# A change to a kernel

A Trainium2 kernel in raw Bass. Each change is traced through the code before it is run; then its result is given, and at the end why.

## The inputs

The reference program's inputs, by name, type and shape:

~~~text
x: float32 [6250, 96]
src: int32 [200000]
dst: int32 [200000]
edge_attr_17: float32 [200000, 17]
edge_attr_32: float32 [200000, 32]
L0_gnn_W: float32 [96, 96]
L0_gnn_b: float32 [96]
L1_gnn_mW1: float32 [128, 96]
L1_gnn_mb1: float32 [96]
L1_gnn_mW2: float32 [96, 96]
L1_gnn_mb2: float32 [96]
L1_gnn_gW1: float32 [128, 96]
L1_gnn_gb1: float32 [96]
L1_gnn_gW2: float32 [96, 1]
L1_gnn_gb2: float32 [1]
L1_gnn_uW1: float32 [192, 96]
L1_gnn_ub1: float32 [96]
L1_gnn_uW2: float32 [96, 96]
L1_gnn_ub2: float32 [96]
L1_gnn_ln_g: float32 [96]
L1_gnn_ln_b: float32 [96]
L2_gnn_W1: float32 [96, 17]
L2_gnn_b1: float32 [96]
L2_gnn_W2: float32 [96, 96]
L2_gnn_b2: float32 [96]
L2_gnn_Ws: float32 [96, 96]
L2_gnn_bs: float32 [96]
L2_gnn_Wn: float32 [96, 96]
L2_gnn_bn: float32 [96]
L3_gnn_W_in: float32 [96, 96]
L3_gnn_b_in: float32 [96]
L3_gnn_gcn_W: float32 [3, 96, 96]
L3_gnn_gcn_b: float32 [3, 96]
L3_gnn_W_out: float32 [96, 96]
L3_gnn_b_out: float32 [96]
~~~

## The kernel

This version passes the check below. Parts that the changes do not touch are left out, as marked.

~~~python
import numpy as np
import concourse.bass as bass
from concourse import mybir
from contextlib import ExitStack
F32 = mybir.dt.float32
I32 = mybir.dt.int32
BF16 = mybir.dt.bfloat16
ALU = mybir.AluOpType
ACT = mybir.ActivationFunctionType
AX = mybir.AxisListType
SP, PE, DVE, POOL, ACTE = (mybir.EngineType.SP, mybir.EngineType.PE, mybir.EngineType.DVE,
                           mybir.EngineType.Pool, mybir.EngineType.Activation)
P = 128
N, D, E = 6250, 96, 200000
EA, EB = 32, 17
NB = -(-N // P)
NP = NB * P
# ... lines 18 to 20 left out
COLS = -(-(-(-E // P)) // SC) * SC
# ... lines 22 to 25 left out
G = 4
# ... lines 27 to 33 left out
GB = 7
GS = NB // GB
# ... lines 36 to 38 left out
        self.sem = ctx.enter_context(nc.semaphore(name))
        self.n = 0
def chain(eng, sig, ins):
    ins.then_inc(sig.sem, 1)
    sig.n += 1
    eng.wait_ge(sig.sem, sig.n)
# ... lines 45 to 50 left out
    def turn(i):
        for s in range(GPI):
            for work, *lags in stages:
                places = [place(i, s, lag) for lag in lags]
                if len(places) > 1 and any(places):
                    work(*places)
                elif places[0]:
                    work(*places[0])
# ... lines 59 to 67 left out
def graph_kernel(nc, x_in, src_in, dst_in, e17, e32, w):
    out_h = w["out"]
    top = ExitStack()
    with top:
        def sem(name):
            return Signal(top, nc, name)
        def sbuf(name, shape, dt=F32, ctx=top):
            return ctx.enter_context(nc.sbuf_tensor(name, shape, dt))
# ... lines 76 to 78 left out
        tab_h = nc.dram_tensor("node_rows", (NP, D), F32, kind="Internal").ap()
        tab2_h = nc.dram_tensor("node_rows_wide", (NP, 2 * D), F32, kind="Internal").ap()
        tab_v = tab_h.rearrange("(b p) d -> p b d", p=P)
        tab2_v = tab2_h.rearrange("(b p) d -> p b d", p=P)
        x = sbuf("x", [P, NB, D])
        h = sbuf("h", [P, NB, D])
        accT = sbuf("accT", [D + 1, NP])
# ... lines 86 to 91 left out
        rdeg = sbuf("rdeg", [P, NB])
        dinv = sbuf("dinv", [P, NB])
        iota = sbuf("iota", [P, P])
        ident = sbuf("ident", [P, P])
        s_sum = sbuf("s_sum", [P, NB])
        s_var = sbuf("s_var", [P, NB])
        s_std = sbuf("s_std", [P, NB])
        s_rstd = sbuf("s_rstd", [P, NB])
        w0 = sbuf("w0", [D + 1, D + 1])
# ... lines 101 to 111 left out
        lng = sbuf("lng", [P, D])
        lnb = sbuf("lnb", [P, D])
        w17 = sbuf("w17", [KB, D])
        w2w = sbuf("w2w", [D + 1, D])
        wsT = sbuf("wsT", [D + 1, D])
        bn_row = sbuf("bn_row", [D + 1, D])
        wnT = sbuf("wnT", [D, D])
        winT = sbuf("winT", [D + 1, D])
        gcnT = sbuf("gcnT", [D, 3, D])
        gcnb = sbuf("gcnb", [P, 3, D])
        woutT = sbuf("woutT", [D + 1, D])
        loaded = sem("loaded")
        made = sem("made")
        vec = sem("vec")
# ... lines 126 to 135 left out
        centred = sem("centred")
        squared = sem("squared")
        variance = sem("variance")
        deviated = sem("deviated")
        normed = sem("normed")
        stored = sem("stored")
        turned = sem("turned")
        turned_kept = sem("turned_kept")
        product = sem("product")
        product_kept = sem("product_kept")
# ... lines 146 to 170 left out
        gate_ready = sem("gate_ready")
        gate1 = sem("gate1")
        def dyn(start, n):
            return bass.ds(start, n)
        sort_ctx = ExitStack()
        with sort_ctx:
# ... lines 177 to 219 left out
            PC = T // 4
            assert T % 4 == 0 and PC <= 512
            ps_ctx = sort_ctx.enter_context(nc.psum_tensor("ps_sort", [P, 8, 512], F32))
            ps = ps_ctx
            with nc.Block("sort") as block:
                @block.sync
                def _(sp):
                    sp.wait_ge(vec.sem, 3)
                    for t, a in ((dst_i, dst_in), (src_i, src_in)):
                        lanes = a[0:(P - 1) * COLS].rearrange("(p j) -> p j", j=COLS)
                        last = a[(P - 1) * COLS:E].rearrange("(p j) -> p j", p=1)
                        sp.dma_start(t[0:96, :], lanes[0:96, :]).then_inc(loaded.sem, 16)
                        sp.dma_start(t[96:P - 1, :], lanes[96:P - 1, :]).then_inc(loaded.sem, 16)
                        sp.dma_start(t[P - 1:P, 0:LAST], last).then_inc(loaded.sem, 16)
                        if t is dst_i:
                            sp.dma_start(next_i[0:P - 2, :], lanes[1:P - 1, 0:1], allow_slow_non_contiguous=True).then_inc(loaded.sem, 16)
                            sp.dma_start(next_i[P - 2:P - 1, :], last[:, 0:1]).then_inc(loaded.sem, 16)
                    sp.wait_ge(rest.sem, 2)
                    sp.dma_start(pairs_h[PADDED:ROWS, :], no_pair[:, :]).then_inc(tails.sem, 16)
                    sp.dma_start(attr_a_h[PADDED:ROWS, :], zeros[:, 0:EA]).then_inc(tails.sem, 16)
                    sp.dma_start(attr_b_h[PADDED:ROWS, :], zeros[:, 0:EB]).then_inc(tails.sem, 16)
                    sp.wait_ge(tails.sem, 48)
# ... lines 242 to 276 left out
                def _(g):
                    g.iota(iota[:, :], [[1, P]], base=0, channel_multiplier=0,
                           allow_small_or_imprecise_dtypes=True).then_inc(made.sem, 1)
                    g.iota(tile_no[:, :], [[1, T]], base=0, channel_multiplier=0,
                           allow_small_or_imprecise_dtypes=True).then_inc(made.sem, 1)
                    g.iota(row_f[:, :], [[P, T]], base=0, channel_multiplier=0,
                           allow_small_or_imprecise_dtypes=True).then_inc(made.sem, 1)
                    g.memset(ident[:, :], 0.0).then_inc(made.sem, 1)
                    g.memset(ones_p[:, :], 1.0).then_inc(made.sem, 1)
                    g.memset(before[:, :], 1.0).then_inc(made.sem, 1)
                    g.wait_ge(made.sem, 6)
                    g.affine_select(out=ident[:, :], in_=ident[:, :], compare_op=ALU.not_equal, fill=1.0,
                                    base=0, pattern=[[-1, P]], channel_multiplier=1).then_inc(made.sem, 1)
                    g.affine_select(out=before[:, :], in_=before[:, :], compare_op=ALU.is_gt, fill=0.0,
                                    base=0, pattern=[[1, P]], channel_multiplier=-1).then_inc(made.sem, 1)
                    g.memset(block_w[:, :], float(P)).then_inc(made.sem, 1)
                MADE = 9
                @block.vector
                def _(v):
# ... lines 296 to 322 left out
                    n0 = vec.n
                    with v.Fori(0, NB) as b:
                        v.tensor_scalar(mask_h[:, :], blk_h[:, :], iota[:, dyn(b, 1)], None, ALU.is_equal,
                                        ALU.add, accum_out=count[:, dyn(b, 1)]).then_inc(vec.sem, 1)
                        v.wait_ge(vec.sem, n0 + b + 1)
# ... lines 328 to 364 left out
                def _(pe):
# ... lines 366 to 372 left out
                    for c in range(4):
                        last = pe.matmul(ps[:, 2 + c, 0:PC], block_w[:, :], tile_no[:, c * PC:(c + 1) * PC],
                                         start=True, stop=True)
                    last.then_inc(columns.sem, 1)
                    pe.wait_ge(columns.sem, 2)
                    for c in range(4):
                        last = pe.matmul(ps[0:1, 2 + c, 0:PC], gap_col[:, :], tile_no[:, c * PC:(c + 1) * PC],
                                         start=True, stop=True)
                    last.then_inc(columns.sem, 1)
            COPIES = 4
            with nc.Block("arrange") as block:
# ... lines 384 to 399 left out
                def _(sp):
                    def load(i, k, last):
# ... lines 402 to 404 left out
                        for st, rows, flat in ((st_a, a_rows, e32), (st_b, b_rows, e17)):
                            sp.dma_start(st[0:96, k], rows[0:96, dyn(col, HC), :]).then_inc(stage_in[k].sem, 16)
                            sp.dma_start(st[96:P - 1, k],
                                         rows[96:P - 1, dyn(col, HC), :]).then_inc(stage_in[k].sem, 16)
# ... lines 409 to 428 left out
                def _(a):
                    with a.If(is_unsorted(ACTE)):
                        a.sem_inc(copied.sem, 16 * COPIES)
                    with a.Else():
                        for to, of, c in ((attr_a_h, e32, EA), (attr_b_h, e17, EB)):
                            a.dma_start(to[0:E, :].rearrange("(p j) c -> p (j c)", p=1600),
                                        of.rearrange("(p j) c -> p (j c)", p=1600)).then_inc(copied.sem, 16)
                            a.dma_start(to[E:PADDED, :].rearrange("(p j) c -> p (j c)", j=ZR),
                                        zeros[0:(PADDED - E) // ZR, 0:ZR * c]).then_inc(copied.sem, 16)
                @block.vector
                def _(v):
                    with v.If(is_unsorted(DVE)):
                        n0 = n_if = vec.n
                        with v.Fori(0, NB) as b:
                            v.tensor_scalar(mask[:, :], blk_f[:, :], iota[:, dyn(b, 1)], None,
                                            ALU.is_equal).then_inc(vec.sem, 1)
                            v.wait_ge(vec.sem, n0 + b * 3 + 1)
                            v.tensor_tensor_scan(rank[:, :], ones_c[:, :], mask[:, :], offs[:, dyn(b, 1)],
                                                 ALU.mult, ALU.add).then_inc(vec.sem, 1)
                            v.wait_ge(vec.sem, n0 + b * 3 + 2)
                            v.sem_inc(passed_v.sem, 1)
                            v.copy_predicated(pos[:, :], mask[:, :].bitcast(I32), rank[:, :]).then_inc(vec.sem, 1)
                            v.wait_ge(vec.sem, n0 + b * 3 + 3)
# ... lines 452 to 465 left out
                def _(g):
# ... lines 467 to 475 left out
                                        out=to, out_offset=bass.IndirectOffsetOnAxis(ap=pos_ring[:, k, j:j + 1], axis=0),
                                        in_=of[:, k, j, :], in_offset=None).then_inc(scattered[k][a].sem, 16)
                        both(g, body)
                        for k in range(2):
                            for a in range(3):
                                g.wait_ge(scattered[k][a].sem, ALL)
# ... lines 482 to 489 stand in the diff
        with nc.Block("ones") as block:
            @block.gpsimd
            def _(g):
                g.memset(hT[D:D + 1, :], 1.0).then_inc(made.sem, 1)
                g.memset(uT[D:D + 1, :], 1.0).then_inc(made.sem, 1)
            @block.vector
            def _(v):
                v.tensor_tensor(wsT[D:D + 1, :], wsT[D:D + 1, :], bn_row[D:D + 1, :], ALU.add).then_inc(vec.sem, 1)
                vec.n += 1
# ... lines 499 to 588 stand in the diff
            with ctx:
                def tmp(name, shape, dt=F32):
                    return sbuf(nc_name(name), shape, dt, ctx)
                def psum(name, shape):
                    return ctx.enter_context(nc.psum_tensor(nc_name(name), shape, F32))
                gw = width + 1 if first else width
                M = D + 1 if (first or kind == "gated") else D
# ... lines 596 to 601 left out
                if kind == "gated":
                    ps_e = psum("ps_e", [P, 2, 2, 512])
                    aT = tmp("aT", [P, 2, P])
                    act_ring = tmp("act_ring", [P, 3, G, 2, D + 1])
                    z = tmp("z", [P, 3, G])
                    th = tmp("th", [P, 3, G])
                    gate = tmp("gate", [P, 3, G])
                if kind == "filter":
                    ps_t = psum("ps_t", [P, 2, 512])
# ... lines 611 to 620 left out
                def past(eng, sig, q):
                    wait_past(eng, sig.sem, base[sig], q)
# ... lines 623 to 650 left out
                def _(g):
# ... lines 652 to 655 left out
                    if kind == "gated":
                        g.memset(act_ring[:, :, :, 0, D:D + 1], 1.0).then_inc(made.sem, 1)
# ... lines 658 to 660 left out
                    def gather(q, turn, r):
                        g.wait_ge(idx_ready[r].sem, base[idx_ready[r]] + (turn + 1) * (16 * (G if first else 1)))
# ... lines 663 to 669 left out
                made.n += {"copy": int(first), "gated": 1, "filter": 2}[kind]
                def rows_in(eng, turn, r):
                    eng.wait_ge(gathered[r].sem, base[gathered[r]] + (turn + 1) * (16 * G))
                def hots_and_adds(v, with_hots, with_adds):
                    if with_adds:
                        qa, _, ra = with_adds
                        cols = nc.values_load_multi_w_load_instructions(
                            tile_col[0:1, dyn(qa * G, G)], [DVE], min_val=0, max_val=(NB - 1) * P,
                            skip_runtime_bounds_check_because="columns of the blocks, at most the last block's")[1]
                        past(v, summed, qa + 1)
                    if with_hots:
                        q, turn, r = with_hots
                        if first:
                            v.wait_ge(idx_ready[r].sem, base[idx_ready[r]] + (turn + 1) * (16 * G))
                            cs = dyn(q * G, G)
                            v.tensor_tensor(lane_all[:, cs], idx_ring[:, r, :, 1], tile_node[:, cs],
# ... lines 686 to 694 stand in the diff
                        if with_hots:
                            lane = lane_all[:, dyn(q * G + j, 1)]
                            if kind == "gated":
                                last = v.tensor_scalar(hots[:, r % 2, j, :], iota[:, :], lane,
                                                       gate[:, r % 3, j:j + 1], ALU.is_equal, ALU.mult)
                            else:
                                last = v.tensor_scalar(hots[:, r % 2, j, :], iota[:, :], lane, None, ALU.is_equal)
                            if j == G - 1:
                                last.then_inc(hot.sem, 1)
                        if with_adds:
                            past(v, added, qa * G + j)
                            acc = accT[0:M, dyn(cols[j], P)]
                            v.tensor_tensor(acc, acc, ps_sum[0:M, ra % 2, j, :], ALU.add).then_inc(added.sem, 1)
                def sum_targets(pe, q, turn, r, what):
                    past(pe, hot, q + 1)
                    past(pe, added, (q - 1) * G)
                    for j in range(G):
                        last = pe.matmul(ps_sum[0:M, r % 2, j, :], what(r, j), hots[:, r % 2, j, :],
                                         start=True, stop=True)
                    last.then_inc(summed.sem, 1)
                def transposes(pe, q, turn, r, kk):
                    pe.wait_ge(attr_ready[r].sem, base[attr_ready[r]] + (turn + 1) * (16 * G))
                    past(pe, attrT_kept, q - 1)
                    pe.sem_inc(passed_t.sem, 1)
                    for j in range(G):
                        last = pe.transpose(ps_t[0:kk, r % 2, j * P:(j + 1) * P], attr_ring[:, r, j, :],
                                            ident[:, :])
                    last.then_inc(attrT.sem, 1)
                def keep_attrT(a, q, turn, r, kk, free):
                    past(a, attrT, q + 1)
                    past(a, free, q - 1)
                    a.activation(aT[:, r % 2, :], ps_t[0:kk, r % 2, :], ACT.Copy).then_inc(attrT_kept.sem, 1)
                if kind == "copy":
                    @block.tensor
                    def _(pe):
                        def work(q, turn, r):
                            rows_in(pe, turn, r)
                            sum_targets(pe, q, turn, r, lambda r, j: rows[:, r, j, 0:M])
                        if first:
                            pe.wait_ge(made.sem, made.n)
                        turns(pe, [(work, 0)])
                    @block.vector
                    def _(v):
                        turns(v, [(lambda new, old: hots_and_adds(v, new, old), 0, 1)])
                    if first:
                        @block.scalar
                        def _(a):
                            def keep(q, turn, r):
                                a.wait_ge(idx_ready[r].sem, base[idx_ready[r]] + (turn + 1) * (16 * G))
                                a.activation(src_all[:, dyn(q * G, G)], idx_ring[:, r, :, 0],
                                             ACT.Copy).then_inc(src_kept.sem, 1)
                            turns(a, [(keep, 0)])
                if kind == "gated":
                    @block.tensor
                    def _(pe):
                        pe.wait_ge(made.sem, made.n)
                        def edge_part(q, turn, r):
                            past(pe, attrT_kept, q + 1)
                            past(pe, edge_used, q - 1)
                            for c in range(2):
                                last = pe.matmul(ps_e[:, r % 2, c, 0:4 * D], aT[:, r % 2, :],
                                                 w1e[:, 2 * c:2 * c + 2, :].rearrange("p j d -> p (j d)"),
                                                 start=True, stop=True)
# ... lines 758 to 764 stand in the diff
                            past(a, edge_used, q + 1)
                            v4 = act_ring[:, r % 3, :, :, 0:D].rearrange("p j a d -> p (j a) d")
                            a.activation(v4, v4, ACT.Gelu).then_inc(edge_act.sem, 1)
                        def tanh(q, turn, r):
                            past(a, logits, q + 1)
# ... lines 770 to 776 stand in the diff
                            v.wait_ge(attr_ready[r].sem, base[attr_ready[r]] + (turn + 1) * (16 * G))
                            past(v, edge_mm, q - 1)
                            v.sem_inc(passed_v.sem, 1)
                            v.transpose(aT[:, r % 2, :], attr_ring[:, r, :, :].rearrange("p c f -> p (c f)"))\
                                .then_inc(attrT_kept.sem, 1)
                        def combine(q, turn, r):
                            rows_in(v, turn, r)
                            past(v, edge_mm, q + 1)
                            past(v, summed, q - 2)
                            for c in range(2):
                                last = v.tensor_tensor(
                                    act_ring[:, r % 3, 2 * c:2 * c + 2, :, 0:D].rearrange("p j a d -> p (j a) d"),
                                    ps_e[:, r % 2, c, 0:4 * D].rearrange("p (j d) -> p j d", d=D),
                                    rows[:, r, 2 * c:2 * c + 2, :].rearrange("p j (a d) -> p (j a) d", d=D), ALU.add)
                            last.then_inc(edge_used.sem, 1)
                        def dots(q, turn, r):
                            past(v, edge_act, q + 1)
                            for j in range(G):
                                last = v.tensor_tensor_reduce(out=act_ring[:, r % 3, j, 1, 0:D], in0=act_ring[:, r % 3, j, 1, 0:D],
# ... lines 796 to 803 stand in the diff
                        pe.wait_ge(made.sem, made.n)
                        def layer1(q, turn, r):
                            past(pe, attrT_kept, q + 1)
                            past(pe, edge_act, q - 1)
                            pe.matmul(ps_e[0:D, r % 2, :], w17[:, :], aT[:, r % 2, :], start=True,
                                      stop=True).then_inc(edge_mm.sem, 1)
                        def layer2(q, turn, r):
                            past(pe, edge_act, q + 1)
                            past(pe, edge_used, q - 1)
                            for j in range(G):
                                last = pe.matmul(ps_w[:, r % 2, j, 0:D], hid[:, r % 2, j * P:(j + 1) * P], w2w[:, :],
                                                 start=True, stop=True)
                            last.then_inc(edge_mm2.sem, 1)
                        turns(pe, [(lambda q, t, r: transposes(pe, q, t, r, KB), 0), (layer1, 1), (layer2, 2),
                                   (lambda q, t, r: sum_targets(pe, q, t, r, lambda r, j: msg[:, r % 3, j, :]), 4)])
                    @block.scalar
                    def _(a):
                        def relu(q, turn, r):
                            past(a, edge_mm, q + 1)
                            past(a, edge_mm2, q - 1)
                            a.activation(hid[0:D, r % 2, :], ps_e[0:D, r % 2, :], ACT.Relu).then_inc(edge_act.sem, 1)
                        turns(a, [(lambda q, t, r: keep_attrT(a, q, t, r, KB, edge_mm), 0), (relu, 1)])
                    @block.vector
                    def _(v):
                        def times(q, turn, r):
                            rows_in(v, turn, r)
                            past(v, edge_mm2, q + 1)
                            past(v, summed, q - 2)
                            v.tensor_tensor(msg[:, r % 3, :, :], ps_w[:, r % 2, :, 0:D], rows[:, r, :, :],
                                            ALU.mult).then_inc(edge_used.sem, 1)
                        turns(v, [(lambda new, old: hots_and_adds(v, new, old), 4, 5), (times, 3)])
# ... lines 835 to 845 left out
                if kind != "copy":
                    for s in (attrT_kept, edge_mm, edge_used, edge_act):
                        s.n += Q
                if kind == "filter":
                    attrT.n += Q
                    edge_mm2.n += Q
                if kind == "gated":
# ... lines 853 to 895 stand in the diff
                a.activation(dinv[:, :], dinv[:, :], ACT.Sqrt).then_inc(act.sem, 1)
            @block.vector
            def _(v):
                v.wait_ge(act.sem, 1)
# ... lines 900 to 922 stand in the diff
        edge_pass("gated", tab2_h, 2 * D)
        with nc.psum_tensor("ps_agg", [P, 2, 512], F32) as ps_a, nc.psum_tensor("ps_hid", [P, 2, 512], F32) as ps_b, \
                nc.psum_tensor("ps_upd", [P, 8, P], F32) as ps_c, nc.Block() as block:
            cuts = ((0, 512), (512, GB * P))
            flat_a = ps_a[:, :, :].rearrange("p a b -> p (a b)")
            flat_b = ps_b[:, :, :].rearrange("p a b -> p (a b)")
            hidden_kept.n += 1
            t0, tk0, h0, hk0, p0, k0 = turned.n, turned_kept.n, hidden.n, hidden_kept.n, product.n, product_kept.n
            @block.tensor
            def _(pe):
                with pe.Fori(0, GS) as s:
                    col = s * (GB * P)
                    pe.wait_ge(turned_kept.sem, s + tk0)
                    for n, (lo, hi) in enumerate(cuts):
                        last = pe.matmul(ps_a[0:D, n, 0:hi - lo], w2m[:, :], accT[:, dyn(col + lo, hi - lo)],
                                         start=True, stop=True)
                    last.then_inc(turned.sem, 1)
                    pe.wait_ge(turned_kept.sem, s + (tk0 + 1))
                    pe.wait_ge(hidden_kept.sem, s + hk0)
                    for n, (lo, hi) in enumerate(cuts):
                        pe.matmul(ps_b[0:D, n, 0:hi - lo], u1x[:, :], hT[0:D, dyn(col + lo, hi - lo)],
                                  start=True, stop=False)
                        last = pe.matmul(ps_b[0:D, n, 0:hi - lo], u1a[:, :], aggT[:, lo:hi], start=False, stop=True)
                    last.then_inc(hidden.sem, 1)
                    pe.wait_ge(hidden_kept.sem, s + (hk0 + 1))
                    pe.wait_ge(product_kept.sem, s + k0)
                    for j in range(GB):
                        last = pe.matmul(ps_c[:, j, 0:D], uT[:, j * P:(j + 1) * P], u2[:, :], start=True, stop=True)
                    last.then_inc(product.sem, 1)
            @block.scalar
            def _(a):
                a.sem_inc(hidden_kept.sem, 1)
                with a.Fori(0, GS) as s:
                    a.wait_ge(turned.sem, s + (t0 + 1))
                    a.activation(aggT[:, :], flat_a[0:D, 0:GB * P], ACT.Copy, scale=0.5).then_inc(turned_kept.sem, 1)
                    a.wait_ge(hidden.sem, s + (h0 + 1))
                    a.activation(uT[0:D, :], flat_b[0:D, 0:GB * P], ACT.Gelu, bias=ub1[:, 0:1])\
                        .then_inc(hidden_kept.sem, 1)
            @block.vector
# ... lines 962 to 1013 stand in the diff
                sp.dma_start(out_h[0:FULL * P, :].rearrange("(b p) d -> p b d", p=P), x[:, 0:FULL, :])\
                    .then_inc(stored.sem, 16)
                sp.dma_start(out_h[FULL * P:N, :], x[0:REST, FULL, :]).then_inc(stored.sem, 16)
                stored.n += 32
                sp.wait_ge(stored.sem, stored.n)
# ... lines 1019 to 1046 left out
~~~

## The check

Each version is built for the chip and then run in the instruction-level simulator with its race detector on. The run must end, and the outputs must be finite and agree with the reference within bounds. A version can fail by a data race, a semaphore race, a deadlock, NaN or inf, wrong values, a read of memory that it has not written, or a refusal by the build. The simulator fills memory that was never written with NaN and refuses most reads of bytes that still belong to an earlier tile.

## Change 1, to the kernel above

~~~diff
--- before.py
+++ after.py
@@ -482,8 +482,8 @@
                     with g.Else():
                         g.sem_inc(scatter_go.sem, 1)
         hT = sbuf("hT", [D + 1, NP])
-        wide = sbuf("wide", [P, GB, 2 * D])
-        part = sbuf("part", [P, GB, D])
+        wide = sbuf("wide", [P, 2, GB, 2 * D])
+        part = sbuf("part", [P, 2, GB, D])
         part2 = sbuf("part2", [P, GB])
         aggT = sbuf("aggT", [D, GB * P])
         uT = sbuf("uT", [D + 1, GB * P])
@@ -499,90 +499,160 @@
                 v.tensor_scalar(half_gb2[:, :], gb2[:, :], 0.5, None, ALU.mult).then_inc(vec.sem, 1)
                 vec.n += 1
                 v.wait_ge(vec.sem, vec.n)
-        def rows_bc(t):
-            return t[:, :].unsqueeze(2).to_broadcast([P, NB, D])
-        def norm_steps(block, src, dst, sq, finish, n_done=1):
+        def step_of(s):
+            return slice(s * GB, (s + 1) * GB)
+        def spread(t, s):
+            return t[:, step_of(s)].unsqueeze(2).to_broadcast([P, GB, D])
+        def norm_steps(block, src, dst, sq, finish):
+            c0, q0 = centred.n, squared.n
             @block.vector
             def _(v):
-                chain(v, vec, v.reduce_sum(s_sum[:, :], src[:, :, :], AX.X))
-                chain(v, vec, v.tensor_scalar(s_sum[:, :], s_sum[:, :], 1.0 / D, None, ALU.mult))
-                chain(v, centred, v.tensor_tensor(dst[:, :, :], src[:, :, :], rows_bc(s_sum), ALU.subtract))
-                v.wait_ge(squared.sem, centred.n)
-                chain(v, vec, v.reduce_sum(s_var[:, :], sq[:, :, :], AX.X))
+                def sums(s):
+                    b = step_of(s)
+                    chain(v, vec, v.reduce_sum(s_sum[:, b], src[:, b, :], AX.X))
+                    chain(v, vec, v.tensor_scalar(s_sum[:, b], s_sum[:, b], 1.0 / D, None, ALU.mult))
+                    v.tensor_tensor(dst[:, b, :], src[:, b, :], spread(s_sum, s), ALU.subtract)\
+                        .then_inc(centred.sem, 1)
+                def variances(s):
+                    v.wait_ge(squared.sem, q0 + s + 1)
+                    v.reduce_sum(s_var[:, step_of(s)], sq[:, step_of(s), :], AX.X).then_inc(vec.sem, 1)
+                    vec.n += 1
+                for s in range(GS):
+                    sums(s)
+                    if s > 0:
+                        variances(s - 1)
+                variances(GS - 1)
+                v.wait_ge(vec.sem, vec.n)
                 chain(v, variance, v.tensor_scalar(s_var[:, :], s_var[:, :], 1.0 / D, EPS, ALU.mult, ALU.add))
-                v.wait_ge(deviated.sem, centred.n)
+                v.wait_ge(centred.sem, c0 + GS)
+                v.wait_ge(deviated.sem, variance.n)
                 chain(v, vec, v.reciprocal(s_rstd[:, :], s_std[:, :]))
-                finish(v)
+                for s in range(GS):
+                    finish(v, s)
             @block.scalar
             def _(a):
-                k = squared.n + 1
-                a.wait_ge(centred.sem, k)
-                a.activation(sq[:, :, :], dst[:, :, :], ACT.Square).then_inc(squared.sem, 1)
-                a.wait_ge(variance.sem, k)
+                for s in range(GS):
+                    a.wait_ge(centred.sem, c0 + s + 1)
+                    a.activation(sq[:, step_of(s), :], dst[:, step_of(s), :], ACT.Square).then_inc(squared.sem, 1)
+                a.wait_ge(variance.sem, variance.n)
                 a.activation(s_std[:, :], s_var[:, :], ACT.Sqrt).then_inc(deviated.sem, 1)
-                squared.n = deviated.n = k
-        def norm_relu(table):
-            with nc.Block() as block, nc.sbuf_tensor(nc_name("sq"), [P, NB, D], F32) as sq:
-                def finish(v):
-                    chain(v, normed, v.scalar_tensor_tensor(out=h[:, :, :], in0=h[:, :, :], scalar=0.0,
-                                                            in1=rows_bc(s_rstd), op0=ALU.max, op1=ALU.mult))
+            centred.n += GS
+            squared.n += GS
+            deviated.n += 1
+        names = [0]
+        def nc_name(s):
+            names[0] += 1
+            return f"{s}_{names[0]}"
+        def turn_step(pe, ps, src, s):
+            for j in range(GB):
+                last = pe.transpose(ps[0:D, s % 2, j // 4, j % 4, :], src[:, s * GB + j, :], ident[:, :])
+            last.then_inc(turned.sem, 1)
+        def keep_turned(a, ps, dstT, s):
+            a.activation(dstT[0:D, s * GB * P:(s + 1) * GB * P],
+                         ps[0:D, s % 2, :, :, :].rearrange("p a b c -> p (a b c)")[:, 0:GB * P],
+                         ACT.Copy).then_inc(turned_kept.sem, 1)
+        def norm_relu(table, turn):
+            with nc.psum_tensor(nc_name("psT"), [P, 2, 2, 4, P], F32) as ps, nc.Block() as block, \
+                    nc.sbuf_tensor(nc_name("sq"), [P, NB, D], F32) as sq:
+                n0, t0, k0 = normed.n, turned.n, turned_kept.n
+                def finish(v, s):
+                    b = step_of(s)
+                    v.scalar_tensor_tensor(out=h[:, b, :], in0=h[:, b, :], scalar=0.0, in1=spread(s_rstd, s),
+                                           op0=ALU.max, op1=ALU.mult).then_inc(normed.sem, 1)
+                    if s == GS - 1:
+                        v.wait_ge(normed.sem, n0 + GS)
                 norm_steps(block, x, h, sq, finish)
+                normed.n += GS
                 @block.gpsimd
                 def _(g):
                     g.memset(accT[:, :], 0.0).then_inc(made.sem, 1)
                 if table:
                     @block.sync
                     def _(sp):
-                        sp.wait_ge(normed.sem, normed.n)
-                        sp.dma_start(tab_v, h[:, :, :]).then_inc(stored.sem, 16)
-                        stored.n += 16
+                        for s in range(GS):
+                            sp.wait_ge(normed.sem, n0 + s + 1)
+                            sp.dma_start(tab_v[:, step_of(s), :], h[:, step_of(s), :]).then_inc(stored.sem, 16)
+                        stored.n += 16 * GS
                         sp.wait_ge(stored.sem, stored.n)
-        names = [0]
-        def nc_name(s):
-            names[0] += 1
-            return f"{s}_{names[0]}"
+                if turn:
+                    @block.tensor
+                    def _(pe):
+                        for s in range(GS):
+                            pe.wait_ge(normed.sem, n0 + s + 1)
+                            if s >= 2:
+                                pe.wait_ge(turned_kept.sem, k0 + s - 1)
+                            turn_step(pe, ps, h, s)
+                    @block.scalar
+                    def _(a):
+                        for s in range(GS):
+                            a.wait_ge(turned.sem, t0 + s + 1)
+                            keep_turned(a, ps, hT, s)
+                    turned.n += GS
+                    turned_kept.n += GS
         def transpose_nodes(src, dstT):
-            with nc.psum_tensor(nc_name("psT"), [P, 2, 4, P], F32) as ps, nc.Block() as block:
-                flat = ps[:, :, :, :].rearrange("p a b c -> p (a b c)")
+            with nc.psum_tensor(nc_name("psT"), [P, 2, 2, 4, P], F32) as ps, nc.Block() as block:
                 t0, k0 = turned.n, turned_kept.n
                 @block.tensor
                 def _(pe):
                     for s in range(GS):
-                        pe.wait_ge(turned_kept.sem, s + k0)
-                        for j in range(GB):
-                            last = pe.transpose(ps[0:D, j // 4, j % 4, :],
-                                                src[:, s * GB + j, :],
-                                                ident[:, :])
-                        last.then_inc(turned.sem, 1)
+                        if s >= 2:
+                            pe.wait_ge(turned_kept.sem, k0 + s - 1)
+                        turn_step(pe, ps, src, s)
                 @block.scalar
                 def _(a):
-                    with a.Fori(0, GS) as s:
-                        a.wait_ge(turned.sem, s + (t0 + 1))
-                        a.activation(dstT[0:D, dyn(s * (GB * P), GB * P)], flat[0:D, 0:GB * P],
-                                     ACT.Copy).then_inc(turned_kept.sem, 1)
+                    for s in range(GS):
+                        a.wait_ge(turned.sem, t0 + s + 1)
+                        keep_turned(a, ps, dstT, s)
                 turned.n += GS
                 turned_kept.n += GS
-        def node_product(terms, width, reader, use_scalar=False, extra=None):
-            per = 1 if width > P else 4
-            banks = -(-GB // (2 if width > P else 4))
-            pitch = 512 // (2 if width > P else 4)
-            with nc.psum_tensor(nc_name("psN"), [P, banks * 512 // pitch, pitch], F32) as ps, \
-                    nc.Block() as block:
-                p0, k0 = product.n, product_kept.n
+        def node_product(terms, width, reader, then=None):
+            pitch = 256 if width > P else P
+            banks = -(-GB * pitch // 512)
+            with ExitStack() as ctx:
+                ps = ctx.enter_context(nc.psum_tensor(nc_name("psN"), [P, 2, banks * 512 // pitch, pitch], F32))
+                if then:
+                    ps_t = ctx.enter_context(nc.psum_tensor(nc_name("psT"), [P, 2, 2, 4, P], F32))
+                block = ctx.enter_context(nc.Block())
+                p0, k0, t0, tk0 = product.n, product_kept.n, turned.n, turned_kept.n
                 @block.tensor
                 def _(pe):
+                    def turn(s):
+                        pe.wait_ge(product_kept.sem, k0 + s + 1)
+                        if s >= 2:
+                            pe.wait_ge(turned_kept.sem, tk0 + s - 1)
+                        turn_step(pe, ps_t, then[0], s)
                     for s in range(GS):
-                        pe.wait_ge(product_kept.sem, s + k0)
+                        if s >= 2:
+                            pe.wait_ge(product_kept.sem, k0 + s - 1)
                         for j in range(GB):
                             for n, (rowsT, k, wt) in enumerate(terms):
-                                last = pe.matmul(ps[:, j, 0:width], rowsT[0:k, (s * GB + j) * P:(s * GB + j + 1) * P], wt,
+                                last = pe.matmul(ps[:, s % 2, j, 0:width],
+                                                 rowsT[0:k, (s * GB + j) * P:(s * GB + j + 1) * P], wt,
                                                  start=(n == 0), stop=(n == len(terms) - 1))
                         last.then_inc(product.sem, 1)
+                        if then and s > 0:
+                            turn(s - 1)
+                    if then:
+                        turn(GS - 1)
                 reader(block, ps, p0)
-                if extra:
-                    extra(block)
                 product.n += GS
                 product_kept.n += GS
+                if then:
+                    @block.scalar
+                    def _(a):
+                        for s in range(GS):
+                            a.wait_ge(turned.sem, t0 + s + 1)
+                            keep_turned(a, ps_t, then[1], s)
+                    @block.sync
+                    def _(sp):
+                        for s in range(GS):
+                            sp.wait_ge(product_kept.sem, k0 + s + 1)
+                            sp.dma_start(tab_v[:, step_of(s), :], then[0][:, step_of(s), :])\
+                                .then_inc(stored.sem, 16)
+                        stored.n += 16 * GS
+                        sp.wait_ge(stored.sem, stored.n)
+                    turned.n += GS
+                    turned_kept.n += GS
         def edge_pass(kind, table, width, first=False):
             recs = kind != "copy"
             ctx = ExitStack()
@@ -686,9 +756,6 @@
                                             ALU.subtract).then_inc(fields.sem, 1)
                             past(v, fields, q + 1)
                         if kind == "gated":
-                            past(v, gate_ready, q + 1)
-                            v.tensor_scalar(gate[:, r % 3, :], th[:, r % 3, :], 1.0, None,
-                                            ALU.add).then_inc(gate1.sem, 1)
                             past(v, gate1, q + 1)
                         past(v, summed, q - 1)
                     for j in range(G):
@@ -758,7 +825,7 @@
                             last.then_inc(edge_mm.sem, 1)
                         turns(pe, [(edge_part, 1),
                                    (lambda q, t, r: sum_targets(pe, q, t, r,
-                                                                lambda r, j: act_ring[:, r % 3, j, 0, :]), 4)])
+                                                                lambda r, j: act_ring[:, r % 3, j, 0, :]), 3)])
                     @block.scalar
                     def _(a):
                         def gelu(q, turn, r):
@@ -770,7 +837,7 @@
                             past(a, gate1, q - 2)
                             a.activation(th[:, r % 3, :], z[:, r % 3, :], ACT.Tanh, bias=half_gb2[:, 0:1],
                                          scale=0.5).then_inc(gate_ready.sem, 1)
-                        turns(a, [(gelu, 2), (tanh, 3)])
+                        turns(a, [(tanh, 3), (gelu, 2)])
                     @block.vector
                     def _(v):
                         def turn_attrs(q, turn, r):
@@ -796,8 +863,12 @@
                                                               in1=gw2[:, :], scale=1.0, scalar=0.0, op0=ALU.mult,
                                                               op1=ALU.add, accum_out=z[:, r % 3, j:j + 1])
                             last.then_inc(logits.sem, 1)
-                        turns(v, [(lambda new, old: hots_and_adds(v, new, old), 4, 5), (combine, 2), (dots, 3),
-                                  (turn_attrs, 0)])
+                        def gates(q, turn, r):
+                            past(v, gate_ready, q + 1)
+                            v.tensor_scalar(gate[:, r % 3, :], th[:, r % 3, :], 1.0, None,
+                                            ALU.add).then_inc(gate1.sem, 1)
+                        turns(v, [(dots, 3), (combine, 2), (gates, 3), (turn_attrs, 0),
+                                  (lambda new, old: hots_and_adds(v, new, old), 3, 4)])
                 if kind == "filter":
                     @block.tensor
                     def _(pe):
@@ -853,43 +924,27 @@
                     for s in (logits, gate_ready, gate1):
                         s.n += Q
         made.n = 11
-        blocks_of = lambda t, s: t[:, dyn(s * GB, GB), :]
-        part_bc = lambda t, s: t[:, dyn(s * GB, GB)].unsqueeze(2).to_broadcast([P, GB, D])
-        def vector_reader(steps, n_chain):
+        def vector_reader(steps):
             def reader(block, ps, p0):
                 @block.vector
                 def _(v):
-                    v0 = vec.n
-                    with v.Fori(0, GS) as s:
-                        v.wait_ge(product.sem, s + (p0 + 1))
-                        k = [0]
-                        def link(ins):
-                            k[0] += 1
-                            ins.then_inc(vec.sem, 1)
-                            v.wait_ge(vec.sem, s * n_chain + (v0 + k[0]))
-                        last = steps(v, s, ps, link)
-                        assert k[0] == n_chain
-                        last.then_inc(product_kept.sem, 1)
-                    vec.n = v0 + n_chain * GS
+                    for s in range(GS):
+                        v.wait_ge(product.sem, p0 + s + 1)
+                        steps(v, s, ps[:, s % 2, 0:GB, :], lambda ins: chain(v, vec, ins))\
+                            .then_inc(product_kept.sem, 1)
             return reader
-        def store(view, src):
-            with nc.Block() as block:
-                @block.sync
-                def _(sp):
-                    sp.dma_start(view, src).then_inc(stored.sem, 16)
-                    stored.n += 16
-                    sp.wait_ge(stored.sem, stored.n)
-        norm_relu(True)
+        norm_relu(True, False)
         made.n += 1
         edge_pass("copy", tab_h, D, first=True)
         def mean_update(v, s, ps, link):
-            link(v.tensor_copy(part2[:, :], ps[:, 0:GB, D]))
-            link(v.tensor_scalar(dinv[:, dyn(s * GB, GB)], part2[:, :], 1.0, None, ALU.add))
+            b = step_of(s)
+            link(v.tensor_copy(part2[:, :], ps[:, :, D]))
+            link(v.tensor_scalar(dinv[:, b], part2[:, :], 1.0, None, ALU.add))
             link(v.tensor_scalar(part2[:, :], part2[:, :], 1.0, None, ALU.max))
-            link(v.reciprocal(rdeg[:, dyn(s * GB, GB)], part2[:, :]))
-            link(v.tensor_tensor(part[:, :, :], ps[:, 0:GB, 0:D], part_bc(rdeg, s), ALU.mult))
-            return v.tensor_tensor(blocks_of(x, s), blocks_of(x, s), part[:, :, :], ALU.add)
-        node_product([(accT, D + 1, w0[:, :])], D + 1, vector_reader(mean_update, 5))
+            link(v.reciprocal(rdeg[:, b], part2[:, :]))
+            link(v.tensor_tensor(part[:, s % 2, :, :], ps[:, :, 0:D], spread(rdeg, s), ALU.mult))
+            return v.tensor_tensor(x[:, b, :], x[:, b, :], part[:, s % 2, :, :], ALU.add)
+        node_product([(accT, D + 1, w0[:, :])], D + 1, vector_reader(mean_update))
         with nc.Block() as block:
             @block.scalar
             def _(a):
@@ -900,23 +955,25 @@
                 v.reciprocal(dinv[:, :], dinv[:, :]).then_inc(vec.sem, 1)
                 vec.n += 1
                 v.wait_ge(vec.sem, vec.n)
-        norm_relu(False)
+        norm_relu(False, True)
         made.n += 1
-        transpose_nodes(h, hT)
         def keep_wide(block, ps, p0):
+            s0, k0 = stored.n, product_kept.n
             @block.scalar
             def _(a):
-                s0 = stored.n
-                with a.Fori(0, GS) as s:
-                    a.wait_ge(product.sem, s + (p0 + 1))
-                    a.wait_ge(stored.sem, s * 16 + s0)
-                    a.activation(wide[:, :, :], ps[:, 0:GB, 0:2 * D], ACT.Copy).then_inc(product_kept.sem, 1)
+                for s in range(GS):
+                    a.wait_ge(product.sem, p0 + s + 1)
+                    if s >= 2:
+                        a.wait_ge(stored.sem, s0 + 16 * (s - 1))
+                    a.activation(wide[:, s % 2, :, :], ps[:, s % 2, 0:GB, 0:2 * D],
+                                 ACT.Copy).then_inc(product_kept.sem, 1)
             @block.sync
             def _(sp):
-                k0, s0 = product_kept.n, stored.n
-                with sp.Fori(0, GS) as s:
-                    sp.wait_ge(product_kept.sem, s + (k0 + 1))
-                    sp.dma_start(tab2_v[:, dyn(s * GB, GB), :], wide[:, :, :]).then_inc(stored.sem, 16)
+                for s in range(GS):
+                    sp.wait_ge(product_kept.sem, k0 + s + 1)
+                    if s > 0:
+                        sp.wait_ge(stored.sem, s0 + 16 * s)
+                    sp.dma_start(tab2_v[:, step_of(s), :], wide[:, s % 2, :, :]).then_inc(stored.sem, 16)
                 stored.n += 16 * GS
                 sp.wait_ge(stored.sem, stored.n)
         node_product([(hT, D + 1, w1n[:, :])], 2 * D, keep_wide)
@@ -962,52 +1019,60 @@
             def _(v):
                 with v.Fori(0, GS) as s:
                     v.wait_ge(product.sem, s + (p0 + 1))
-                    v.tensor_tensor(blocks_of(h, s), blocks_of(h, s), ps_c[:, 0:GB, 0:D], ALU.add)\
+                    hs = h[:, dyn(s * GB, GB), :]
+                    v.tensor_tensor(hs, hs, ps_c[:, 0:GB, 0:D], ALU.add)\
                         .then_inc(product_kept.sem, 1)
             for sig in (turned, turned_kept, hidden, hidden_kept, product, product_kept):
                 sig.n += GS
         def over_d(t):
-            return t[:, :].unsqueeze(1).to_broadcast([P, NB, D])
+            return t[:, :].unsqueeze(1).to_broadcast([P, GB, D])
         with nc.Block() as block, nc.sbuf_tensor("sq_l1", [P, NB, D], F32) as sq:
-            def finish(v):
-                chain(v, vec, v.tensor_tensor(h[:, :, :], h[:, :, :], rows_bc(s_rstd), ALU.mult))
-                chain(v, vec, v.tensor_tensor(h[:, :, :], h[:, :, :], over_d(lng), ALU.mult))
-                chain(v, vec, v.tensor_tensor(h[:, :, :], h[:, :, :], over_d(lnb), ALU.add))
-                chain(v, vec, v.tensor_tensor(x[:, :, :], x[:, :, :], h[:, :, :], ALU.add))
+            def finish(v, s):
+                hs, xs = h[:, step_of(s), :], x[:, step_of(s), :]
+                chain(v, vec, v.tensor_tensor(hs, hs, spread(s_rstd, s), ALU.mult))
+                chain(v, vec, v.tensor_tensor(hs, hs, over_d(lng), ALU.mult))
+                chain(v, vec, v.tensor_tensor(hs, hs, over_d(lnb), ALU.add))
+                chain(v, vec, v.tensor_tensor(xs, xs, hs, ALU.add))
             norm_steps(block, h, h, sq, finish)
-        norm_relu(True)
+        norm_relu(True, True)
         made.n += 1
-        transpose_nodes(h, hT)
         edge_pass("filter", tab_h, D)
         def relu_add(v, s, ps, link):
-            return v.scalar_tensor_tensor(out=blocks_of(x, s), in0=ps[:, 0:GB, 0:D], scalar=0.0,
-                                          in1=blocks_of(x, s), op0=ALU.max, op1=ALU.add)
-        node_product([(hT, D + 1, wsT[:, :]), (accT, D, wnT[:, :])], D, vector_reader(relu_add, 0))
-        norm_relu(False)
+            xs = x[:, step_of(s), :]
+            return v.scalar_tensor_tensor(out=xs, in0=ps[:, :, 0:D], scalar=0.0, in1=xs, op0=ALU.max, op1=ALU.add)
+        node_product([(hT, D + 1, wsT[:, :]), (accT, D, wnT[:, :])], D, vector_reader(relu_add))
+        norm_relu(False, True)
         made.n += 1
-        transpose_nodes(h, hT)
         cur = h
         scaled = sbuf("scaled", [P, NB, D])
         def enter(v, s, ps, link):
-            link(v.tensor_scalar(blocks_of(cur, s), ps[:, 0:GB, 0:D], 0.0, None, ALU.max))
-            return v.tensor_tensor(blocks_of(scaled, s), blocks_of(cur, s), part_bc(dinv, s), ALU.mult)
-        node_product([(hT, D + 1, winT[:, :])], D, vector_reader(enter, 1))
+            b = step_of(s)
+            link(v.tensor_scalar(cur[:, b, :], ps[:, :, 0:D], 0.0, None, ALU.max))
+            return v.tensor_tensor(scaled[:, b, :], cur[:, b, :], spread(dinv, s), ALU.mult)
+        def convolve_of(layer, again):
+            def convolve(v, s, ps, link):
+                b = step_of(s)
+                link(v.tensor_tensor(part[:, s % 2, :, :], ps[:, :, 0:D], spread(dinv, s), ALU.mult))
+                link(v.tensor_tensor(part[:, s % 2, :, :], part[:, s % 2, :, :],
+                                     gcnb[:, layer, :].unsqueeze(1).to_broadcast([P, GB, D]), ALU.add))
+                last = v.scalar_tensor_tensor(out=cur[:, b, :], in0=part[:, s % 2, :, :], scalar=0.0,
+                                              in1=cur[:, b, :], op0=ALU.max, op1=ALU.add)
+                if not again:
+                    return last
+                link(last)
+                return v.tensor_tensor(scaled[:, b, :], cur[:, b, :], spread(dinv, s), ALU.mult)
+            return convolve
+        node_product([(hT, D + 1, winT[:, :])], D, vector_reader(enter), then=(scaled, accT))
         for layer in range(3):
-            store(tab_v, scaled[:, :, :])
-            transpose_nodes(scaled, accT)
             edge_pass("copy", tab_h, D)
-            def convolve(v, s, ps, link):
-                link(v.tensor_tensor(part[:, :, :], ps[:, 0:GB, 0:D], part_bc(dinv, s), ALU.mult))
-                link(v.tensor_tensor(part[:, :, :], part[:, :, :],
-                                     gcnb[:, layer, :].unsqueeze(1).to_broadcast([P, GB, D]), ALU.add))
-                link(v.scalar_tensor_tensor(out=blocks_of(cur, s), in0=part[:, :, :], scalar=0.0,
-                                            in1=blocks_of(cur, s), op0=ALU.max, op1=ALU.add))
-                return v.tensor_tensor(blocks_of(scaled, s), blocks_of(cur, s), part_bc(dinv, s), ALU.mult)
-            node_product([(accT, D, gcnT[:, layer, :])], D, vector_reader(convolve, 3))
+            again = layer < 2
+            node_product([(accT, D, gcnT[:, layer, :])], D, vector_reader(convolve_of(layer, again)),
+                         then=(scaled, accT) if again else None)
         transpose_nodes(cur, hT)
         def finish_x(v, s, ps, link):
-            return v.tensor_tensor(blocks_of(x, s), ps[:, 0:GB, 0:D], blocks_of(x, s), ALU.add)
-        node_product([(hT, D + 1, woutT[:, :])], D, vector_reader(finish_x, 0))
+            xs = x[:, step_of(s), :]
+            return v.tensor_tensor(xs, ps[:, :, 0:D], xs, ALU.add)
+        node_product([(hT, D + 1, woutT[:, :])], D, vector_reader(finish_x))
         with nc.Block() as block:
             @block.sync
             def _(sp):
~~~

### Trace

1. The hunks, in the diff's order.
- `wide` becomes `[P, 2, GB, 2 * D]` and `part` becomes `[P, 2, GB, D]`, which adds 5376 + 2688 bytes per partition.
- `norm_steps` is cut into GS = 7 steps of 7 blocks (NB = 49). It touches `s_sum`, `s_var`, `centred`, `squared`, `vec`, `variance` and `deviated`.
- `norm_relu` gains PE turns, ACT copies into `hT`, and seven stores.
- `transpose_nodes` and `node_product` get two PSUM slots. `node_product` gains `then`: transposes into `accT` and stores to `tab_v`.
- In the gated `edge_pass`, the gate add becomes stage `gates`, and lags and orders change on PE, ACT and DVE.
- `vector_reader`, the step functions and `keep_wide` are unrolled. `store`, `blocks_of`, `part_bc` and `rows_bc` go.

2. Space. `psT` is `[P, 2, 2, 4, P]`: 2·2·4·128·4 = 8192 B, four banks. `psN` at width 96 or 97 has pitch 128 and `banks` = 2, giving `[P, 2, 8, 128]` = 8192 B. With `then`, 8192 + 8192 = 16384 B, exactly PSUM. At width 192, pitch 256 and `banks` = 4 give 2·8·256·4 = 16384 B, with `then` absent. Each 192-column output stays inside half a bank. The SBUF total cannot be formed, and the growth is 8064 B.

3. When do the engine bodies run? The old `keep_wide` read `product_kept.n` inside its sync body although `product_kept.n += GS` follows the reader call, and it used k0 + 1 as the first wait. The bodies therefore run at once, in text order. In `norm_steps` the vector body runs `chain(v, variance, ...)` first, so the scalar body's `a.wait_ge(variance.sem, variance.n)` sees the new count. `deviated.n` and `variance.n` both rise by one per norm.

4. `norm_steps` by hand. s = 0: two chained ops on `s_sum[:, 0:7]`, then the subtract increments `centred` to c0+1. s = 1: the same on 7:14, then `variances(0)` waits `squared` q0+1. ACT squares step 0 after c0+1, so no cycle forms. s = 6 is followed by `variances(5)` and `variances(6)`. Can the unwaited `vec` increment of `variances` satisfy a later chain early? The next chain waits for a total that includes both, so no.
`v.wait_ge(vec.sem, vec.n)` covers all of `s_var` before the scale. Does `finish` overwrite `h` while ACT still squares it? `variances(6)` waited q0+7, which closes that. `centred` c0+7 closes DVE's own write before read. The Trainium skill's Vector page warns that drain does not make that safe, so this wait is needed, and it is present.

5. `norm_relu`. Step s increments `normed` to n0+s+1; SP and PE wait exactly that. The seven stores share `stored`, and only the full total is awaited. PE at s = 2 waits `turned_kept` k0+1, so slot 0 has been copied out; at s = 6 it waits k0+5, meaning step 4, the same slot. ACT reads banks of one slot while PE writes the other slot's, so the bank × quadrant collision rule on the Trainium skill's PSUM page is respected. ACT runs its squares, then Sqrt, then its copies. `normed` needs only the Sqrt, so there is no cycle. Two `@block.scalar` bodies now share a block; the printed lines do not show how the builder joins them, and nothing printed forbids it. `hT` row D is filled in block "ones".

6. The AP in `keep_turned`: `ps[0:D, s % 2, :, :, :]` leaves p, a, b, c with a=2, b=4, c=128, which is 1024 columns cut to 896. The destination `s * 896` to `(s + 1) * 896` ends at 6272 = NP.

7. `node_product`. PE at s = 2 waits `product_kept` k0+1, which frees slot 0. With `then`, after matmuls s it runs `turn(s - 1)`, waiting k0+s. DVE reaches that from `product` s, already issued, so no deadlock.
Does ACT overwrite `accT` while matmuls read it in the convolve layers? ACT writes columns of step s after `turned` t0+s+1, and PE turned s after `product_kept` s+1, itself after `product` s+1. Matmuls of later steps read other columns. Closed. The store reads `scaled` of step s after the same `product_kept`, whose increment sits on the op that writes `scaled`.

8. The step functions. In `mean_update`, `part[:, s % 2]` is read last at step s by the op that increments `product_kept`, and rewritten at s+2 after the five chained ops of s+1 and four of s+2. `part2` is consumed inside chained ops. `convolve` either links `last` and returns the `scaled` op, or returns `last` unlinked, so each instruction gets one increment. `ps[:, :, D]` is column 96 of pitch 128, written because width is 97.

9. `keep_wide`. SP issues store s only after `stored` ≥ s0+16s, so stores are serial. ACT at s = 2 waits s0+16, store 0 complete, before rewriting `wide` slot 0; at s = 6 it waits s0+80, stores 0 to 4. No other DMA can fill the count, which answers the shared-semaphore warning on the Trainium skill's DMA page.

10. The gated pass at middle turn t. DVE: `dots`(t-3), `combine`(t-2), `gates`(t-3), `turn_attrs`(t), hots(t-3) with adds(t-4). ACT: `tanh`(t-3), `gelu`(t-2). PE: `edge_part`(t-1), `sum_targets`(t-3).
Deadlock? At t = 10, `dots`(7) needs `gelu`(7), which is ACT turn 9, needing `combine`(7) at DVE turn 9. `combine`(8) needs `edge_part`(8), PE turn 9. `gates`(7) needs `tanh`(7), the first work of ACT turn 10, needing `dots`(7), already issued. Hots(7) then frees `sum_targets`(7), PE turn 10. Adds(6) needs `sum_targets`(6), PE turn 9, which needed hots(6) of DVE turn 9. Had `gelu` stayed before `tanh`, it would still clear through `combine`(8). No cycle.

11. First turns: t = 3 is the first for `dots`(0), `tanh`(0), `gates`(0), hots(0) and `sum_targets`(0); adds is absent through `any(places)`. In the last DVE turn only adds(Q-1) remains. The drain of `turns` is left out; its lags come from the stage list.

12. Buffers in that pass. `z` slot q%3: `dots`(q) rewrites what `tanh`(q-3) read; `gates`(q-1), a turn earlier, waited `gate_ready` ≥ q. `th`: `past(a, gate1, q - 2)` covers `gates`(q-3). `gate`: hots waits `past(v, gate1, q + 1)`; its rewrite by `gates`(q) comes after `combine` waited for `summed` of an even later group than q-3. `act_ring`: `combine` waits `summed` q-2, so `sum_targets`(q-3) has finished. `hots` slot q%2: `past(v, summed, q - 1)`. `ps_sum`: `past(pe, added, (q - 1) * G)`. Each closes on a wait, at these lags and in this stage order.

13. Removed names: no printed later line uses `store`, `blocks_of`, `part_bc` or `rows_bc`; `over_d` now has GB and meets 7-block slices. `nc_name` moves above its first call.

14. Weighing. No fault was found. The riskiest new access is ACT rewriting `accT` in the block whose matmuls read it; `a.wait_ge(turned.sem, t0 + s + 1)`, met only by transposes issued after those matmuls, closes it. What remains is the doubled scalar body, the full PSUM and the unseen SBUF total. The forecast is a pass.

Verdict before the run: it passes the check (chance of passing: 80 in 100).

### Result

The version passed the check.

## Why change 1 passed

A near version failed with a data race:

~~~text
RaceCondition: Single-core race (core 0)
WRITE(part) without proper synchronization with prior op READ(part) which is DVE instruction #25489, but this WRITE is only synchronized with DVE instructions through #25488.
Prior Instruction I-12721 : DVE TensorScalarPtr wait:S[vec]>=474 out=[dt.float32@h_set:[[4704, 128], [1, 672]]] in=[dt.float32@part_set:[[672, 128], [1, 672]], 0, dt.float32@h_set:[[4704, 128], [1, 672]]] op0=AluOpType.max reverse0=False op1=AluOpType.add reverse1=False apply_transpose=False is_tensor_scalar_addr=False is_scalar_tensor_tensor=True is_tensor_tensor_scan=False negate_second_output=False  update:S[product_kept]++1
[cut]
~~~

From that version to this one:

~~~diff
--- before.py
+++ after.py
@@ -484,5 +484,5 @@
         hT = sbuf("hT", [D + 1, NP])
         wide = sbuf("wide", [P, 2, GB, 2 * D])
-        part = sbuf("part", [P, GB, D])
+        part = sbuf("part", [P, 2, GB, D])
         part2 = sbuf("part2", [P, GB])
         aggT = sbuf("aggT", [D, GB * P])
@@ -500,6 +500,4 @@
                 vec.n += 1
                 v.wait_ge(vec.sem, vec.n)
-        def rows_bc(t):
-            return t[:, :].unsqueeze(2).to_broadcast([P, NB, D])
         def step_of(s):
             return slice(s * GB, (s + 1) * GB)
@@ -945,6 +943,6 @@
             link(v.tensor_scalar(part2[:, :], part2[:, :], 1.0, None, ALU.max))
             link(v.reciprocal(rdeg[:, b], part2[:, :]))
-            link(v.tensor_tensor(part[:, :, :], ps[:, :, 0:D], spread(rdeg, s), ALU.mult))
-            return v.tensor_tensor(x[:, b, :], x[:, b, :], part[:, :, :], ALU.add)
+            link(v.tensor_tensor(part[:, s % 2, :, :], ps[:, :, 0:D], spread(rdeg, s), ALU.mult))
+            return v.tensor_tensor(x[:, b, :], x[:, b, :], part[:, s % 2, :, :], ALU.add)
         node_product([(accT, D + 1, w0[:, :])], D + 1, vector_reader(mean_update))
         with nc.Block() as block:
@@ -1055,8 +1053,8 @@
             def convolve(v, s, ps, link):
                 b = step_of(s)
-                link(v.tensor_tensor(part[:, :, :], ps[:, :, 0:D], spread(dinv, s), ALU.mult))
-                link(v.tensor_tensor(part[:, :, :], part[:, :, :],
+                link(v.tensor_tensor(part[:, s % 2, :, :], ps[:, :, 0:D], spread(dinv, s), ALU.mult))
+                link(v.tensor_tensor(part[:, s % 2, :, :], part[:, s % 2, :, :],
                                      gcnb[:, layer, :].unsqueeze(1).to_broadcast([P, GB, D]), ALU.add))
-                last = v.scalar_tensor_tensor(out=cur[:, b, :], in0=part[:, :, :], scalar=0.0,
+                last = v.scalar_tensor_tensor(out=cur[:, b, :], in0=part[:, s % 2, :, :], scalar=0.0,
                                               in1=cur[:, b, :], op0=ALU.max, op1=ALU.add)
                 if not again:
~~~

The weakest place is `convolve` in the last layer. `again = layer < 2` makes layer 2 take `return last`, so the `scalar_tensor_tensor` that reads `part` increments only `product_kept`, and DVE never waits for it. In layers 0 and 1, `link(last)` covers that read.

In the near version, the next step's first op writes the same single `part`. The message fits: the prior read has `op0=AluOpType.max`, reads `part_set` with 672 columns (7·96), writes `h_set` and updates `S[product_kept]++1`. The write was ordered only through #25488, likely the linked bias add, one short of the read #25489. The printed part of the message does not name the writer; by the code it is the next step's `tensor_tensor` by `dinv`, the first write of `part` after that read.

Here `part[:, s % 2, :, :]` sends step s+1 to the other half. The half of step s is rewritten at s+2, after both `link` waits of s+1. Those wait for DVE ops later than the read. The rule, from the message, is that a wait orders DVE instructions through the one waited for.

The kernel before the change had one `part` too, but linked that read in every layer, before the `scaled` op. `mean_update` also reads `part` unlinked last, but four linked ops precede its next write of `part`.

On a chip. No chip run of this version is shown, and a pass in the simulator leaves that open.

The trace in hindsight. The forecast was right, but its reasons miss the likeliest break. Step 8 came closest: it traced the reuse of `part` in `mean_update`, where four linked ops already separate the read from the next write. For `convolve` it checked only that each instruction gets one increment, and did not follow the unlinked read of `part` into the next steps. Step 14 then named `accT` as the riskiest access.

One clause is false: step 4 calls the `centred` c0+7 wait needed, but `variances(6)` already waits for `squared` q0+7, which ACT raises only after `centred` c0+7, so by the printed waits it is redundant. 

The pass settles the doubts left open in steps 2, 5 and 11 for the simulator: the space total, two scalar bodies in one block, and the left-out drain of `turns`.

To carry over. When an unrolled step returns its last op unlinked, so that its engine no longer waits for it, check which buffer that op reads and whether a waited later op on that engine precedes the next write of the same half.
